# A change to a kernel

A Trainium2 kernel in Tile for eight cores. Each change is traced through the code before it is run; then its result is given, and at the end why.

## The reference

~~~python
import numpy as np
import jax
import jax.numpy as jnp
def _softmax(x, axis=-1):
    return jax.nn.softmax(x, axis=axis)
def _gelu(x):
    return jax.nn.gelu(x, approximate=True)
def _silu(x):
    return jax.nn.silu(x)
def _sigmoid(x):
    return jax.nn.sigmoid(x)
def _layernorm(x, axis=-1, eps=1e-05):
    m = jnp.mean(x, axis=axis, keepdims=True)
    v = jnp.var(x, axis=axis, keepdims=True)
    return (x - m) / jnp.sqrt(v + eps)
def _scatter_add(tgt, idx, src, axis=0):
    return tgt.at[idx].add(src)
def _segment_sum(src, seg, n):
    return jax.ops.segment_sum(src, seg, n)
kernel_name = 'mk_seq_preln_d1_jaxref_r8_125019'
def setup_float32(seed: int=0):
    np.random.seed(seed)
    _w = jnp.asarray
    def _L0_attn_setup():
        import jax, jax.numpy as jnp
        import numpy as np
        B, S, HID = (1, 256, 512)
        NH, NKV = (32, 8)
        HD = HID // NH
        GROUPS = NH // NKV
        ROPE_THETA = 10000.0
        def _rope_cos_sin(seq_len, head_dim, dtype=jnp.float32):
            inv_freq = 1.0 / ROPE_THETA ** (jnp.arange(0, head_dim, 2, dtype=jnp.float32) / head_dim)
            t = jnp.arange(seq_len, dtype=jnp.float32)
            freqs = jnp.outer(t, inv_freq)
            emb = jnp.concatenate([freqs, freqs], axis=-1)
            return (jnp.cos(emb).astype(dtype), jnp.sin(emb).astype(dtype))
        def _rotate_half(x):
            x1, x2 = jnp.split(x, 2, axis=-1)
            return jnp.concatenate([-x2, x1], axis=-1)
        def _apply_rope(x, cos, sin):
            return x * cos[None, None] + _rotate_half(x) * sin[None, None]
        key = jax.random.key(0)
        k1, k2, k3, k4, k5 = jax.random.split(key, 5)
        return {'hidden_states': jax.random.normal(k1, (B, S, HID), jnp.float32), 'Wq': jax.random.normal(k2, (NH * HD, HID), jnp.float32) * 0.02, 'Wk': jax.random.normal(k3, (NKV * HD, HID), jnp.float32) * 0.02, 'Wv': jax.random.normal(k4, (NKV * HD, HID), jnp.float32) * 0.02, 'Wo': jax.random.normal(k5, (HID, NH * HD), jnp.float32) * 0.02}
    _L0_attn_in = _L0_attn_setup()
    def _L0_ffn_setup():
        import jax, jax.numpy as jnp
        import numpy as np
        HIDDEN = 512
        INTER = 1376
        key = jax.random.key(0)
        k0, k1, k2, k3 = jax.random.split(key, 4)
        scale_h = 1.0 / np.sqrt(HIDDEN)
        scale_i = 1.0 / np.sqrt(INTER)
        return {'x': jax.random.normal(k0, (4, 32, HIDDEN), dtype=jnp.float32), 'w_gate': jax.random.normal(k1, (INTER, HIDDEN), dtype=jnp.float32) * scale_h, 'w_up': jax.random.normal(k2, (INTER, HIDDEN), dtype=jnp.float32) * scale_h, 'w_down': jax.random.normal(k3, (HIDDEN, INTER), dtype=jnp.float32) * scale_i}
    _L0_ffn_in = _L0_ffn_setup()
    _d = {'L0_attn_hidden_states': _L0_attn_in['hidden_states'], 'L0_attn_Wq': _L0_attn_in['Wq'], 'L0_attn_Wk': _L0_attn_in['Wk'], 'L0_attn_Wv': _L0_attn_in['Wv'], 'L0_attn_Wo': _L0_attn_in['Wo'], 'L0_ffn_w_gate': _L0_ffn_in['w_gate'], 'L0_ffn_w_up': _L0_ffn_in['w_up'], 'L0_ffn_w_down': _L0_ffn_in['w_down']}
    _x0 = _d['L0_attn_hidden_states']
    _d['L0_attn_hidden_states'] = jax.random.normal(jax.random.fold_in(jax.random.key(0), 1), (2, 1024, 512), dtype=_x0.dtype)
    del _x0
    return _d
def reference_float32(L0_attn_hidden_states, L0_attn_Wq, L0_attn_Wk, L0_attn_Wv, L0_attn_Wo, L0_ffn_w_gate, L0_ffn_w_up, L0_ffn_w_down):
    def _L0_attn_ref(hidden_states, Wq, Wk, Wv, Wo):
        import jax, jax.numpy as jnp
        import numpy as np
        B, S, HID = (1, 256, 512)
        NH, NKV = (32, 8)
        HD = HID // NH
        GROUPS = NH // NKV
        ROPE_THETA = 10000.0
        def _rope_cos_sin(seq_len, head_dim, dtype=jnp.float32):
            inv_freq = 1.0 / ROPE_THETA ** (jnp.arange(0, head_dim, 2, dtype=jnp.float32) / head_dim)
            t = jnp.arange(seq_len, dtype=jnp.float32)
            freqs = jnp.outer(t, inv_freq)
            emb = jnp.concatenate([freqs, freqs], axis=-1)
            return (jnp.cos(emb).astype(dtype), jnp.sin(emb).astype(dtype))
        def _rotate_half(x):
            x1, x2 = jnp.split(x, 2, axis=-1)
            return jnp.concatenate([-x2, x1], axis=-1)
        def _apply_rope(x, cos, sin):
            return x * cos[None, None] + _rotate_half(x) * sin[None, None]
        bsz, q_len, _ = hidden_states.shape
        q = (hidden_states @ Wq.T).reshape(bsz, q_len, NH, HD).transpose(0, 2, 1, 3)
        k = (hidden_states @ Wk.T).reshape(bsz, q_len, NKV, HD).transpose(0, 2, 1, 3)
        v = (hidden_states @ Wv.T).reshape(bsz, q_len, NKV, HD).transpose(0, 2, 1, 3)
        cos, sin = _rope_cos_sin(q_len, HD, hidden_states.dtype)
        q = _apply_rope(q, cos, sin)
        k = _apply_rope(k, cos, sin)
        k = jnp.repeat(k, GROUPS, axis=1)
        v = jnp.repeat(v, GROUPS, axis=1)
        scale = 1.0 / jnp.sqrt(jnp.asarray(HD, hidden_states.dtype))
        logits = jnp.einsum('bhqd,bhkd->bhqk', q, k) * scale
        causal = jnp.tril(jnp.ones((q_len, q_len), dtype=bool))
        logits = jnp.where(causal[None, None], logits, jnp.finfo(logits.dtype).min)
        attn = jax.nn.softmax(logits, axis=-1)
        out = jnp.einsum('bhqk,bhkd->bhqd', attn, v)
        out = out.transpose(0, 2, 1, 3).reshape(bsz, q_len, NH * HD)
        return out @ Wo.T
    def _L0_ffn_ref(x, w_gate, w_up, w_down):
        import jax, jax.numpy as jnp
        import numpy as np
        HIDDEN = 512
        INTER = 1376
        gate = jax.nn.silu(jnp.einsum('bsh,ih->bsi', x, w_gate))
        up = jnp.einsum('bsh,ih->bsi', x, w_up)
        return jnp.einsum('bsi,hi->bsh', gate * up, w_down)
    x = L0_attn_hidden_states
    x = x + _L0_attn_ref(_layernorm(x, axis=-1), L0_attn_Wq, L0_attn_Wk, L0_attn_Wv, L0_attn_Wo)
    x = x + _L0_ffn_ref(_layernorm(x, axis=-1), L0_ffn_w_gate, L0_ffn_w_up, L0_ffn_w_down)
    return x
_drawn_inputs = setup_float32
def setup_float32(seed=0):
    import zlib
    import numpy as np
    out = dict(_drawn_inputs(seed))
    spreads = {}
    factors = {'L0_attn_Wq': 8.0, 'L0_attn_Wk': 8.0, 'L0_attn_Wv': 2.691, 'L0_attn_Wo': 2.788}
    for name, (base, spread) in spreads.items():
        noise = np.random.default_rng([zlib.crc32(name.encode()), seed]).standard_normal(out[name].shape)
        drawn = base * np.exp(spread * noise) if base else spread * noise
        out[name] = jnp.asarray(drawn.astype(out[name].dtype))
    for name, factor in factors.items():
        out[name] = (out[name] * factor).astype(out[name].dtype)
    return out
def setup_inputs():
    return {k: jnp.asarray(v).astype(jnp.bfloat16) for k, v in setup_float32(0).items()}
def reference(**inputs):
    out = reference_float32(**{k: v.astype(jnp.float32) for k, v in inputs.items()})
    return jax.tree.map(lambda v: v.astype(jnp.bfloat16), out)
~~~

## The kernel

This version passes the check below.

~~~python
from contextlib import ExitStack
import numpy as np
import ml_dtypes
from concourse import bass, mybir
from concourse.libnrt import PhysicalAddress, get_dma_mask_from_physical, logical_to_physical_core_id
F32 = mybir.dt.float32
BF = mybir.dt.bfloat16
FP = mybir.dt.float16
I32 = mybir.dt.int32
AF = mybir.ActivationFunctionType
OP = mybir.AluOpType
AX = mybir.AxisListType
NEG = -1.0e9
GUESS = 28.0
THRESH = 0.2495
GROUPS = [list(range(8))]
def input_shard_spec():
    return {"L0_attn_hidden_states": ("core_a", None, None)}
def _tables():
    inv = 1.0 / 10000.0 ** (np.arange(0, 16, 2, dtype=np.float32) / 16.0)
    t = np.arange(1024, dtype=np.float32)
    fr = np.outer(t, inv)
    cos = np.concatenate([np.cos(fr), np.cos(fr)], -1)
    sin = np.concatenate([-np.sin(fr), np.sin(fr)], -1)
    cs = np.stack([cos, sin], 1).astype(np.float16)
    kcs = np.ascontiguousarray(cs.reshape(8, 128, 2, 16).transpose(1, 2, 0, 3))
    qcs = np.ascontiguousarray(cs.reshape(2, 128, 4, 2, 16).transpose(2, 1, 3, 0, 4))
    v = np.arange(32)
    p = np.arange(128)
    L = np.zeros((4, 128, 128), np.float32)
    for i in range(4):
        m = (4 * v[:, None] + i < p[None]) & (p[None] <= 4 * v[:, None] + i + 4)
        L[i] = np.tile(np.where(m, NEG, 0.0), (4, 1))
    R = np.tile(np.where(v[:, None] >= v[None], 1.0, 0.0), (4, 1))
    tt = np.arange(128)
    kk = np.arange(512)
    M = np.stack([np.where(kk[None] <= 4 * tt[:, None] + i, 0.0, NEG) for i in range(4)])
    pos = 4 * tt[None] + np.arange(4)[:, None]
    sh = np.select([pos < 1, pos < 2, pos < 4, pos < 8, pos < 16, pos < 32], [0.0, 6.0, 11.0, 16.0, 20.0, 24.0], GUESS) / 8.0
    G = np.stack([sh, -sh], -1).astype(np.float32)
    bf = ml_dtypes.bfloat16
    return G, kcs, qcs, L.astype(bf), R.astype(bf), M.astype(bf), np.eye(128, dtype=np.float32)
def kernel(tc, ins, outs):
    nc = tc.nc
    x = ins["L0_attn_hidden_states"]
    wq, wk, wv, wo = (ins["L0_attn_W" + s] for s in "qkvo")
    wg, wu, wd = ins["L0_ffn_w_gate"], ins["L0_ffn_w_up"], ins["L0_ffn_w_down"]
    out = outs[0]
    pid = nc.partition_id()
    own = pid % 4
    G_h, kcs_h, qcs_h, L_h, R_h, M_h, eye = _tables()
    dram = lambda a, n: nc.inline_tensor(a, name=n)
    kcs_d, qcs_d = dram(kcs_h, "kcs_d"), dram(qcs_h, "qcs_d")
    G_d = dram(G_h, "G_d")
    L_d, R_d, M_d = dram(L_h, "L_d"), dram(R_h, "R_d"), dram(M_h, "M_d")
    eyef_d = dram(eye.astype(np.float16), "eyef_d")
    eyeb_d = dram(eye.astype(ml_dtypes.bfloat16), "eyeb_d")
    with ExitStack() as es:
        sb = es.enter_context(tc.sbuf_pool(name="sb", bufs=1))
        wk_ = es.enter_context(tc.sbuf_pool(name="wk", bufs=2))
        pp = es.enter_context(tc.sbuf_pool(name="pp", bufs=4))
        sps = es.enter_context(tc.psum_pool(name="sps", bufs=3))
        spo = es.enter_context(tc.psum_pool(name="spo", bufs=1))
        spm = es.enter_context(tc.psum_pool(name="spm", bufs=1))
        def wide(dt=F32):
            return sps.tile([128, 2, 512 if dt == F32 else 1024], dt, name="S", tag="S")
        def bank(shape, dt=F32, big=False):
            if big:
                return sps.tile(shape, dt, name="S", tag="S")
            return spm.tile(shape, dt, name="mp", tag="misc")
        xT = sb.tile([128, 4, 1024], BF, name="xT")
        wkvT = sb.tile([128, 4, 256], BF, name="wkvT")
        wqT = sb.tile([128, 4, 512], BF, name="wqT")
        woT = sb.tile([128, 4, 512], BF, name="woT")
        wgT = sb.tile([128, 4, 1376], BF, name="wgT")
        wuT = sb.tile([128, 4, 1376], BF, name="wuT")
        wdT = sb.tile([128, 11, 512], BF, name="wdT")
        xo = sb.tile([128, 2, 512], BF, name="xo")
        kcs = sb.tile([128, 2, 8, 16], FP, name="kcs")
        qcs = sb.tile([128, 2, 2, 16], FP, name="qcs")
        Lm = sb.tile([128, 128], BF, name="Lm")
        Rm = sb.tile([128, 32], BF, name="Rm")
        Mk = sb.tile([128, 512], BF, name="Mk")
        idf = sb.tile([128, 128], FP, name="idf")
        idb = sb.tile([128, 128], BF, name="idb")
        onesb = sb.tile([128, 128], BF, name="onesb")
        Gs = sb.tile([128, 2, 2], F32, name="Gs")
        mhalf = sb.tile([128, 4], F32, name="mhalf")
        x0 = x[0]
        xor = x0.rearrange("(c t four) h -> t c (four h)", c=2, four=4)[:, :, bass.ds(own * 512, 512)]
        nc.vector.memset(mhalf[:], -0.5)
        nc.vector.memset(Gs[:, 1, 0:1], GUESS / 8.0)
        nc.vector.memset(Gs[:, 1, 1:2], -GUESS / 8.0)
        hot = sb.tile([128, 512], BF, name="hot")
        junk = sb.tile([128, 4], F32, name="junk")
        nc.vector.memset(onesb[:], 1.0 / 512.0)
        nc.vector.memset(hot[:], 0.0)
        nc.sync.dma_start_transpose(wkvT[:, :, 0:128], wk[:, :])
        nc.sync.dma_start_transpose(wqT[:], wq[:, :])
        nc.sync.dma_start_transpose(xT[:, :, 0:512], x0[0:512, :])
        nc.sync.dma_start_transpose(wkvT[:, :, 128:256], wv[:, :])
        nc.sync.dma_start_transpose(xT[:, :, 512:1024], x0[512:1024, :])
        nc.sync.dma_start(Mk[:], M_d.rearrange("i t k -> t i k")[:, bass.ds(own, 1), :])
        nc.sync.dma_start(Lm[:], L_d.rearrange("i t k -> t i k")[:, bass.ds(own, 1), :])
        nc.sync.dma_start(Rm[:], R_d[:])
        nc.sync.dma_start(idb[:], eyeb_d[:])
        nc.sync.dma_start_transpose(woT[:], wo[:, :])
        nc.sync.dma_start_transpose(wgT[:], wg[:, :])
        nc.sync.dma_start_transpose(wuT[:], wu[:, :])
        nc.sync.dma_start_transpose(wdT[:, 0:10, :], wd[:, 0:1280])
        nc.sync.dma_start_transpose(wdT[:, 10:11, :], wd[:, 1248:1376])
        nc.scalar.dma_start(xo[:, 0:1, :], xor[:, 0:1, :])
        nc.gpsimd.dma_start(idf[:], eyef_d[:])
        nc.gpsimd.dma_start(qcs[:], qcs_d.rearrange("i t a c d -> t i (a c d)")[:, bass.ds(own, 1), :])
        nc.gpsimd.dma_start(kcs[:], kcs_d[:])
        nc.gpsimd.dma_start(xo[:, 1:2, :], xor[:, 1:2, :])
        nc.gpsimd.dma_start(Gs[:, 0:1, :], G_d.rearrange("i t k -> t i k")[:, bass.ds(own, 1), :])
        KT = [sb.tile([128, 2, 512], FP, name=f"KT{b}") for b in range(2)]
        V = [sb.tile([128, 4, 8, 32], BF, name=f"V{b}") for b in range(2)]
        ktok = [sb.tile([128, 4, 8, 32], FP, name=f"ktok{b}") for b in range(2)]
        qtok = [sb.tile([128, 32, 32], FP, name=f"qtok{c}") for c in range(2)]
        qsel = [sb.tile([128, 2, 4, 32], FP, name=f"qsel{c}") for c in range(2)]
        for b in range(2):
            nc.vector.memset(qtok[b][:, :, 16:32], 0.0)
            nc.vector.memset(qsel[b][:, :, :, 16:32], 0.0)
            nc.vector.memset(ktok[b][:, :, :, 17:32], 0.0)
            nc.vector.memset(ktok[b][:, :, :, 16:17], 32.0)
            nc.vector.memset(V[b][:, :, :, 17:32], 0.0)
            nc.vector.memset(V[b][:, :, :, 16:17], 1.0)
        class Stats:
            def __init__(self, n, name):
                self.n = n
                self.st = sb.tile([128, n, 6], F32, name=name + "_st")
                self.mv = sb.tile([128, n, 2], F32, name=name + "_mv")
                self.rs = sb.tile([128, n], F32, name=name + "_rs")
            def bn(self, k, src):
                nc.vector.bn_stats(self.st[:, k, :], src)
            def rstd(self):
                for k in range(self.n):
                    nc.vector.bn_aggr(self.mv[:, k, :], self.st[:, k, :])
                nc.vector.tensor_scalar(self.rs[:], self.mv[:, :, 1], 1e-5, None, OP.add)
                nc.gpsimd.tensor_tensor(self.rs[:], self.rs[:], mhalf[:, 0:self.n], OP.pow)
                return self
        wC = sb.tile([128, 4, 256], FP, name="wkvC")
        def centred(a, eng):
            cs = slice(128 * a, 128 * a + 128)
            mp = wide()
            for c in range(4):
                nc.tensor.matmul(mp[:, 0, 0:128], onesb[:], wkvT[:, c, cs], start=c == 0, stop=c == 3)
            yield
            mean = mp[:, 0, 0:128]
            if eng is nc.gpsimd:
                wm = sb.tile([128, 128], F32, name="wm")
                nc.scalar.copy(wm[:], mean)
                mean = wm[:]
                yield
            eng.tensor_tensor(wC[:, :, cs], wkvT[:, :, cs], mean.unsqueeze(1).to_broadcast([128, 4, 128]), OP.subtract)
        def kv_project(b, pv, a, tiles=range(4)):
            cs = slice(128 * a, 128 * a + 128)
            for k in tiles:
                kt = 4 * b + k
                for c in range(4):
                    nc.tensor.matmul(pv[:, k, cs], xT[:, c, kt * 128:(kt + 1) * 128], wC[:, c, cs],
                                     start=c == 0 and k % 2 == 0 and (a == 0 or b == 1), stop=c == 3, skip_group_check=True)
        kraws = [sb.tile([128, 4, 8, 16], FP, name=f"kraw{b}") for b in range(2)]
        kcss = [sb.tile([128, 2, 4, 16], FP, name=f"kcs{b}") for b in range(2)]
        def kv_rope(b, eng, lo, n):
            ks = slice(lo, lo + n)
            kraw = kraws[b]
            t1 = sb.tile([128, n, 8, 16], FP, name=f"kt1{b}{lo}")
            t2 = sb.tile([128, n, 8, 16], FP, name=f"kt2{b}{lo}")
            eng.tensor_tensor(t1[:], kraw[:, ks], kcss[b][:, 0, ks, :].unsqueeze(2).to_broadcast([128, n, 8, 16]), OP.mult)
            for d, s in ((slice(0, 8), slice(8, 16)), (slice(8, 16), slice(0, 8))):
                eng.tensor_tensor(t2[:, :, :, d], kraw[:, ks, :, s], kcss[b][:, 1, ks, d].unsqueeze(2).to_broadcast([128, n, 8, 8]), OP.mult)
            eng.tensor_tensor(ktok[b][:, ks, :, 0:16], t1[:], t2[:], OP.add)
        def k_transpose(b, tp):
            for h in range(2):
                for k in range(4):
                    nc.tensor.transpose(tp[:, h, k, :], ktok[b][:, k, 4 * h:4 * h + 4, :], idf[:])
        sq = [sb.tile([128, 4, 512], BF, name=f"xsq{b}") for b in range(2)]
        krs = [sb.tile([128, 4], F32, name=f"krs{b}") for b in range(2)]
        def square(b, c, eng):
            src = xT[:, c, 512 * b:512 * b + 512]
            if eng is nc.scalar:
                nc.scalar.activation(sq[b][:, c], src, AF.Square)
            else:
                eng.tensor_tensor(sq[b][:, c], src, src, OP.mult)
        def sums(b, a, st):
            for k in range(4):
                for c in range(4):
                    src = sq[b][:, c, k * 128:(k + 1) * 128] if a else xT[:, c, 512 * b + k * 128:512 * b + (k + 1) * 128]
                    nc.tensor.matmul(st[:, b, a, k:k + 1], src, onesb[:, 0:1], start=b == 0 and a == 0 and k == 0 and c == 0, stop=c == 3, skip_group_check=True)
        def krstd(b, st):
            m, rs = sb.tile([128, 4], F32, name=f"km{b}"), krs[b]
            nc.vector.tensor_copy(m[:], st[:, b, 0, :])
            yield
            nc.vector.tensor_tensor(m[:], m[:], m[:], OP.mult)
            yield
            nc.vector.scalar_tensor_tensor(rs[:], st[:, b, 1, :], 1e-5, m[:], OP.add, OP.subtract)
            nc.gpsimd.tensor_tensor(rs[:], rs[:], mhalf[:], OP.pow)
        def kscale(b, eng):
            eng.tensor_tensor(kcss[b][:], kcs[:, :, 4 * b:4 * b + 4, :], krs[b][:].unsqueeze(1).unsqueeze(3).to_broadcast([128, 2, 4, 16]), OP.mult)
        def v_out(b, pv):
            for k in range(4):
                nc.scalar.activation(V[b][:, k, :, 0:16], pv[:, k, 128:256].rearrange("p (g d) -> p g d", d=16), AF.Identity, scale=krs[b][:, k:k + 1])
        wq5 = wqT[:].rearrange("p k (h g j d) -> p k h j g d", h=2, g=4, j=4)
        def transpose4(src, dt, idt, name, eng=None):
            tp = bank([128, 4, 128], dt)
            for k in range(4):
                nc.tensor.transpose(tp[:, k, :], src[:, k * 128:(k + 1) * 128], idt[:])
            t = wk_.tile([128, 4, 128], dt, name=name)
            (eng or nc.vector.tensor_copy)(t[:], tp[:])
            yield
            return t
        def q_norm(c, st):
            xn = wk_.tile([128, 512], FP, name="xn")
            nc.vector.tensor_scalar(xn[:], xo[:, c, :], st.mv[:, 0, 0:1], st.rs[:, 0:1], OP.subtract, OP.mult)
            return xn
        def q_project(c, xnT):
            mp = bank([128, 32, 16], F32, True)
            for h in range(2):
                for k in range(4):
                    nc.tensor.matmul(mp[:, 16 * h:16 * h + 16, :].rearrange("p (j g) d -> p j g d", g=4), xnT[:, k, :], wq5[:, k, h],
                                     start=k == 0 and h == 0, stop=k == 3, skip_group_check=True)
            return mp
        def q_out(c, mp, both=True):
            qraw = wk_.tile([128, 32, 16], FP, name="qraw")
            sq = wk_.tile([128, 32, 16], F32, name="sq")
            nc.scalar.copy(qraw[:], mp[:])
            if both:
                nc.scalar.activation(sq[:], mp[:], AF.Square)
            return qraw, sq
        def q_rope(c, qraw):
            q = qtok[c]
            t1 = wk_.tile([128, 32, 16], FP, name="qo1")
            t2 = wk_.tile([128, 32, 16], FP, name="qo2")
            nc.vector.tensor_tensor(t1[:], qraw[:], qcs[:, 0, c, :].unsqueeze(1).to_broadcast([128, 32, 16]), OP.mult)
            yield
            for d, s in ((slice(0, 8), slice(8, 16)), (slice(8, 16), slice(0, 8))):
                nc.vector.tensor_tensor(t2[:, :, d], qraw[:, :, s], qcs[:, 1, c, d].unsqueeze(1).to_broadcast([128, 32, 8]), OP.mult)
                yield
            nc.vector.tensor_tensor(q[:, :, 0:16], t1[:], t2[:], OP.add)
        def q_back(c, sq):
            q, big = qtok[c], c == 0
            n2 = wk_.tile([128, 32], F32, name="n2")
            top = wk_.tile([128, 1], F32, name="top")
            sel = wk_.tile([128, 32], F32, name="sel")
            qs = wk_.tile([128, 2, 4, 64], FP, name="qs")
            nc.vector.tensor_reduce(n2[:], sq[:], AX.X, OP.add)
            nc.vector.tensor_reduce(top[:], n2[:], AX.X, OP.max)
            yield
            nc.vector.scalar_tensor_tensor(qs[:].rearrange("p h j (g d) -> p (h j g) d", d=16), n2[:].unsqueeze(2).to_broadcast([128, 32, 16]), top[:],
                                           q[:, :, 0:16], OP.is_ge, OP.mult)
            nc.vector.tensor_tensor(qs[:, :, 0:2], qs[:, :, 0:2], qs[:, :, 2:4], OP.add)
            nc.vector.tensor_tensor(qsel[c][:, :, :, 0:16], qs[:, :, 0].rearrange("p h (g d) -> p h g d", d=16),
                                    qs[:, :, 1].rearrange("p h (g d) -> p h g d", d=16), OP.add)
            nc.vector.tensor_scalar(sel[:], n2[:], top[:], None, OP.is_ge)
            yield
            tp = bank([128, 2, 128], FP)
            for h in range(2):
                nc.tensor.transpose(tp[:, h, :], qsel[c][:, h], idf[:])
            pass
            qsT = wk_.tile([128, 2, 128], FP, name="qsT")
            nc.vector.tensor_copy(qsT[:], tp[:])
            yield
            mx = wk_.tile([128, 2], F32, name="smx")
            for kb in range(c + 1):
                if kb:
                    yield
                S = bank([128, 512], F32)
                for h in range(2):
                    nc.tensor.matmul(S[:], qsT[:, h, :], KT[kb][:, h, :], start=h == 0, stop=h == 1)
                if kb == c:
                    tr = wk_.tile([128, 512], BF, name="trash")
                    nc.vector.tensor_tensor_reduce(tr[:], S[:], Mk[:], 1.0, NEG * 4, OP.add, OP.max, mx[:, kb:kb + 1])
                else:
                    nc.vector.tensor_reduce(mx[:, kb:kb + 1], S[:], AX.X, OP.max)
            if c == 1:
                nc.vector.tensor_tensor(mx[:, 0:1], mx[:, 0:1], mx[:, 1:2], OP.max)
            nc.vector.tensor_scalar(mx[:, 0:1], mx[:, 0:1], -1.0 / 32.0, Gs[:, c, 0:1], OP.mult, OP.add)
            nc.vector.tensor_scalar(q[:, :, 16], sel[:], mx[:, 0:1], Gs[:, c, 1:2], OP.mult, OP.add)
            yield
            return (yield from q_transpose(c, False))
        def q_transpose(c, big):
            q = qtok[c]
            QT = wk_.tile([128, 2, 4, 128], FP, name="QT")
            tp = bank([128, 2, 4, 128], FP, big)
            for h in range(2):
                for j in range(4):
                    nc.tensor.transpose(tp[:, h, j, :], q[:, 16 * h + 4 * j:16 * h + 4 * j + 4, :], idf[:])
            for h in range(2):
                nc.vector.tensor_copy(QT[:, h], tp[:, h])
            yield
            return QT
        fl = sb.tile([128, 2, 2, 4, 4], F32, name="fl")
        def flag():
            mn = sb.tile([128, 1], BF, name="flm")
            bad = sb.tile([1, 1], I32, name="flb")
            nc.vector.tensor_reduce(mn[:], fl[:].rearrange("p c h j g -> p (c h j g)"), AX.X, OP.min)
            yield
            mp = bank([1, 1], F32, True)
            nc.tensor.matmul(mp[:], mn[:], onesb[:, 0:1], start=True, stop=True)
            nc.vector.tensor_scalar(bad[:], mp[:], THRESH, None, OP.is_lt)
            yield
            return nc.values_load(bad[0:1, 0:1], min_val=0, max_val=1)
        def true_max(c):
            q = qtok[c]
            nc.vector.memset(q[:, :, 16:17], 0.0)
            QT = run(q_transpose(c, True))
            ml = sb.tile([128, c + 1, 32], F32, name=f"ml{c}")
            for hd in range(32):
                h, j, gg = hd // 16, hd // 4 % 4, hd % 4
                r = slice(32 * gg, 32 * gg + 32)
                for kb in range(c + 1):
                    S = bank([128, 512], F32, True)
                    nc.tensor.matmul(S[:], QT[r, h, j, :], KT[kb][r, h, :], start=True, stop=True, tile_position=(32 * gg, 0), skip_group_check=True)
                    tr = wk_.tile([128, 512], BF, name="trash")
                    if kb == c:
                        nc.vector.tensor_tensor_reduce(tr[:], S[:], Mk[:], 1.0, NEG * 4, OP.add, OP.max, ml[:, kb, hd:hd + 1])
                    else:
                        nc.vector.tensor_reduce(ml[:, kb, hd:hd + 1], S[:], AX.X, OP.max)
            if c == 1:
                nc.vector.tensor_tensor(ml[:, 0, :], ml[:, 0, :], ml[:, 1, :], OP.max)
            nc.vector.tensor_scalar(q[:, :, 16], ml[:, 0, :], -1.0 / 32.0, None, OP.mult)
            return run(q_transpose(c, True))
        class Attention:
            def __init__(self, c, QT, checked=True):
                self.c, self.QT, self.checked = c, QT, checked
                self.A = wk_.tile([128, 32, 16], FP, name="A")
                self.P = {}
                self.rounds = [(h, kt) for h in range(2) for kt in range(4 * c + 4)]
            def W(self, kt):
                return 128 - max(0, 32 * (kt - 4 * self.c))
            def scores(self, h, kt, warm=0):
                W, QT = self.W(kt), self.QT
                diag = kt >= 4 * self.c
                S2 = [wide() for _ in range(2)]
                for _ in range(warm):
                    nc.tensor.matmul(S2[0][:, 0, :], onesb[:], hot[:], start=True, stop=True, skip_group_check=True)
                for m in range(2 if diag else 1):
                    for gg in range(4):
                        r = slice(32 * gg, 32 * gg + 32)
                        Sv = S2[gg // 2][:, gg % 2, 0:4 * W].rearrange("p (j w) -> p j w", w=W)
                        if m == 0:
                            nc.tensor.matmul(Sv, KT[kt // 4][r, h, (kt % 4) * 128:(kt % 4 + 1) * 128], QT[r, h, :, 128 - W:128],
                                             start=True, stop=not diag, tile_position=(32 * gg, 0), skip_group_check=True)
                        else:
                            nc.tensor.matmul(Sv[:, :, 0:32], Lm[r, :], Rm[r, :].unsqueeze(1).to_broadcast([32, 4, 32]),
                                             start=False, stop=True, tile_position=(32 * gg, 0), skip_group_check=True)
                P = pp.tile([128, 4, 512], BF, name="P")
                self.P[h, kt] = P
                for gp in range(2):
                    nc.scalar.activation(P[:, 2 * gp:2 * gp + 2, 0:4 * W], S2[gp][:, :, 0:4 * W], AF.Exp, scale=0.25)
            def values(self, h, kt):
                W = self.W(kt)
                if kt == 0:
                    self.O = spo.tile([128, 4, 128], F32, name="O")
                P = self.P.pop((h, kt))
                last = kt == 4 * self.c + 3
                for gg in range(4):
                    nc.tensor.matmul(self.O[32 * gg:32 * gg + 32, :, 128 - W:128], V[kt // 4][:, kt % 4, 4 * h + gg, :],
                                     P[:, gg, 0:4 * W].rearrange("p (j w) -> p j w", w=W),
                                     start=kt == 0, stop=last, tile_position=(0, 32 * gg), skip_group_check=True)
                if last:
                    self.Os = wk_.tile([128, 4, 128], BF, name="Os")
                    if self.c == 1 and h == 1:
                        nc.scalar.copy(self.Os[:], self.O[:])
                    else:
                        nc.vector.tensor_copy(self.Os[:], self.O[:])
                    return self.normalise(h, self.Os, self.checked)
            def normalise(self, h, Os, checked=True):
                tp = bank([128, 4, 4, 32], BF)
                for j in range(4):
                    nc.tensor.transpose(tp[:, j, :, :], Os[:, j, :], idb[:])
                pass
                rl = wk_.tile([128, 4, 4], F32, name="rl")
                nc.vector.reciprocal(rl[:], tp[:, :, :, 16])
                if checked:
                    t = wk_.tile([128, 4, 4], F32, name="rlc")
                    nc.gpsimd.tensor_scalar(t[:], rl[:], 1.0e26, None, OP.is_le)
                    nc.gpsimd.tensor_scalar(fl[:, self.c, h], rl[:], 1.0e-30, None, OP.is_ge)
                    nc.gpsimd.tensor_tensor(fl[:, self.c, h], fl[:, self.c, h], t[:], OP.mult)
                nc.vector.tensor_tensor(self.A[:, 16 * h:16 * h + 16, :].rearrange("p (g j) d -> p j g d", j=4),
                                        tp[:, :, :, 0:16], rl[:].unsqueeze(3).to_broadcast([128, 4, 4, 16]), OP.mult)
                yield
        ys = [Stats(1, f"sy{c}") for c in range(2)]
        def rest(c, A, yo, tail):
            y = sb.tile([128, 512], F32, name=f"y{c}")
            yn = sb.tile([128, 512], FP, name=f"yn{c}")
            yield from rest_a(c, A, y, yn, tail)
            yield
            if not tail:
                yield
            yield from rest_b(c, y, yn, yo, tail)
        def rest_a(c, A, y, yn, tail):
            AT = yield from transpose4(A[:].rearrange("p h d -> p (h d)"), FP, idf, "AT")
            mp = bank([128, 512], F32, tail)
            if tail:
                nc.tensor.matmul(mp[:], idb[:], xo[:, c, :], start=True, stop=False)
            for k in range(4):
                nc.tensor.matmul(mp[:], AT[:, k, :], woT[:, k, :], start=k == 0 and not tail, stop=k == 3)
            st = ys[c]
            if tail:
                yield
                st.bn(0, mp[:])
                nc.scalar.copy(y[:], mp[:])
                st.rstd()
                yield
            else:
                nc.vector.tensor_tensor(y[:], mp[:], xo[:, c, :], OP.add)
                st.bn(0, y[:])
            if not tail:
                st.rstd()
            mv, rs = st.mv, st.rs
            nc.vector.tensor_scalar(yn[:], y[:], mv[:, 0, 0:1], rs[:, 0:1], OP.subtract, OP.mult)
            yield
        def rest_b(c, y, yn, yo, tail):
            ynT = yield from transpose4(yn, FP, idf, "ynT", nc.scalar.copy if tail else None)
            hT = wk_.tile([128, 11, 128], BF, name="hT")
            if not tail:
                nc.vector.memset(wdT[0:32, 10, :], 0.0)
            def gate_up(t0, n):
                busy[0] = True
                if tail:
                    S = wide()
                    gp, up = (S[:, i, 0:n * 128].rearrange("p (m t) -> p m t", t=128) for i in range(2))
                else:
                    S = bank([128, 4, 128])
                    gp, up = S[:, 0:n], S[:, 2:2 + n]
                for w, ps in ((wgT, gp), (wuT, up)):
                    for m in range(n):
                        s = 1248 if t0 + m == 10 else (t0 + m) * 128
                        for k in range(4):
                            nc.tensor.matmul(ps[:, m, :], w[:, k, s:s + 128], ynT[:, k, :],
                                             start=k == 0 and m == 0 and (tail or w is wgT), stop=k == 3, skip_group_check=True)
                return n, gp, up
            def act(t0, n, gp, up):
                th = wk_.tile([128, 4, 128], BF, name="th")
                nc.scalar.activation(th[:, 0:n, :], gp, AF.Tanh, scale=0.5 if tail else 1.0)
                if tail:
                    a = wk_.tile([128, 4, 128], BF, name="sgb")
                    u = wk_.tile([128, 4, 128], BF, name="sgu")
                    nc.scalar.activation(u[:, 0:n, :], up, AF.Copy, scale=0.5)
                    nc.vector.scalar_tensor_tensor(a[:, 0:n, :], th[:, 0:n, :], 1.0, gp, OP.add, OP.mult)
                    nc.vector.tensor_tensor(hT[:, t0:t0 + n, :], a[:, 0:n, :], u[:, 0:n, :], OP.mult)
                else:
                    a = wk_.tile([128, 4, 128], BF, name="sgb")
                    nc.vector.scalar_tensor_tensor(a[:, 0:n, :], th[:, 0:n, :], 1.0, gp, OP.add, OP.mult)
                    nc.vector.tensor_tensor(hT[:, t0:t0 + n, :], a[:, 0:n, :], up, OP.mult)
            if tail:
                parts = [(t0, gate_up(t0, n)) for t0, n in ((0, 4), (4, 4), (8, 2), (10, 1))]
                for t0, p in parts:
                    act(t0, *p)
                for h in range(2):
                    mp = bank([128, 256], F32, h == 1)
                    hs = slice(256 * h, 256 * h + 256)
                    for m in range(11):
                        nc.tensor.matmul(mp[:], hT[:, m, :], wdT[:, m, hs], start=m == 0, stop=m == 10)
                    nc.vector.tensor_tensor(yo[c][:, hs], mp[:], y[:, hs], OP.add)
                    yield
                return
            else:
                last = None
                for t0 in range(0, 11, 2):
                    n, gp, up = gate_up(t0, min(2, 11 - t0))
                    gu = wk_.tile([128, 2, 2, 128], BF, name="gu")
                    nc.vector.tensor_scalar(gu[:, 0, 0:n], gp, 0.5, None, OP.mult)
                    nc.vector.tensor_copy(gu[:, 1, 0:n], up)
                    if last:
                        act(*last)
                    last = (t0, n, gu[:, 0, 0:n], gu[:, 1, 0:n])
                    yield
                act(*last)
                yield
            mp = bank([128, 512], F32, True)
            for m in range(11):
                nc.tensor.matmul(mp[:], hT[:, m, :], wdT[:, m, :], start=m == 0, stop=m == 10)
                if m in (3, 6, 8, 10):
                    yield
            nc.vector.tensor_tensor(yo[c][:], mp[:], y[:], OP.add)
        yo = [sb.tile([128, 512], BF, name=f"yo{c}") for c in range(2)]
        rc = [sb.tile([128, 8, 512], BF, name=f"rc{c}") for c in range(2)]
        def send(cc, c, hs, k):
            dv = out.rearrange("b (c t i) h -> c t b i h", c=2, i=4)[c]
            for arm in tc.SwitchCoreId([mybir.EngineType.Pool, mybir.EngineType.SP], n=128):
                base = arm.logical - arm.logical % 8
                me = arm.logical % 8
                phys = [logical_to_physical_core_id(base + r, 0, trn_type="TRN2") for r in range(8)]
                masks = [get_dma_mask_from_physical(phys[r], phys[0]) for r in range(8)]
                if me:
                    pa = PhysicalAddress.from_phys(phys[0])
                    cc.remote_dma(rc[c][:, me, hs], yo[c][:, hs], remote_sem=cc.sems[k], pid=pa.pnc, routing_id=pa.rid, dma_engine_mask=masks[me])
                else:
                    cc.wait_entry_barrier(synchronizes=[rc[c][:, :, hs]])
                    nc.sync.dma_start(out=dv[:, 0, 0, hs], in_=yo[c][:, hs])
                    cc.wait_inc(cc.sems[k], sum(bin(masks[r]).count("1") for r in range(1, 8)), acquire=[rc[c][:, :, hs]])
                    nc.sync.dma_start(out=dv[:, 0, 1:4, hs], in_=rc[c][:, 1:4, hs])
                    nc.sync.dma_start(out=dv[:, 1, :, hs], in_=rc[c][:, 4:8, hs])
        def run(g):
            while True:
                try:
                    next(g)
                except StopIteration as e:
                    return e.value
        class Filler:
            def __init__(self):
                self.q, self.out, self.urgent, self.held = [], {}, [], None
            def add(self, key, g):
                self.q.append((key, g))
            def step(self):
                if not self.q and not self.urgent:
                    return False
                if self.urgent and not self.held:
                    self.q.insert(0, (None, self.urgent.pop(0)))
                key, g = self.q[0]
                try:
                    self.held = next(g)
                except StopIteration as e:
                    self.out[key] = e.value
                    self.q.pop(0)
                    self.held = None
                return True
            def drain(self):
                while self.step():
                    pass
        ENG = {mybir.EngineType.PE, mybir.EngineType.Activation, mybir.EngineType.DVE, mybir.EngineType.Pool}
        def heat(n, big=False):
            warm = bank([128, 512], F32, True) if big else spo.tile([128, 512], F32, name="O")
            for _ in range(n):
                nc.tensor.matmul(warm[:], onesb[:], hot[:], start=True, stop=True, skip_group_check=True)
        sx0, sx1 = Stats(1, "sx0"), Stats(1, "sx1")
        def side1(qb):
            next(qb)
            yield
            next(qb)
            yield
            tp = bank([128, 2, 4, 128], FP)
            k_transpose(1, tp)
            nc.vector.tensor_copy(KT[1][:], tp[:].rearrange("p h k t -> p h (k t)"))
            yield
            return (yield from qb)
        es.enter_context(tc.manual_schedule(engines=ENG))
        if True:
            heat(8)
            nc.scalar.activation(junk[:], mhalf[:], AF.Exp)
            sx0.bn(0, xo[:, 0, :])
            sx0.rstd()
            w = centred(0, nc.vector)
            next(w)
            run(w)
            xn0 = q_norm(0, sx0)
            heat(2)
            xnT0 = run(transpose4(xn0, FP, idf, "xnT"))
            heat(1)
            mp0 = q_project(0, xnT0)
            sx1.bn(0, xo[:, 1, :])
            sx1.rstd()
            qraw0, sq0 = q_out(0, mp0)
            xn1 = q_norm(1, sx1)
            for c in range(3):
                square(0, c, nc.vector)
            square(0, 3, nc.scalar)
            heat(2)
            pv0 = wide()[:].rearrange("p a (b n) -> p (a b) n", n=256)
            kv_project(0, pv0, 0)
            nc.scalar.copy(kraws[0][:].rearrange("p k g d -> p k (g d)"), pv0[:, :, 0:128])
            st = spo.tile([128, 2, 2, 4], F32, name="O")
            sums(0, 0, st)
            sums(0, 1, st)
            w = centred(1, nc.gpsimd)
            next(w)
            tp1 = bank([128, 4, 128], FP)
            for k in range(4):
                nc.tensor.transpose(tp1[:, k, :], xn1[:, k * 128:(k + 1) * 128], idf[:])
            wm = next(w)
            xnT1 = wk_.tile([128, 4, 128], FP, name="xnT")
            nc.scalar.copy(xnT1[:], tp1[:])
            qr, ks = q_rope(0, qraw0), krstd(0, st)
            next(qr)
            next(ks)
            next(qr)
            next(ks)
            next(qr)
            run(ks)
            run(qr)
            run(w)
            pv1 = wide()[:].rearrange("p a (b n) -> p (a b) n", n=256)
            kv_project(1, pv1, 0)
            sums(1, 0, st)
            mp1 = q_project(1, xnT1)
            for c in range(4):
                square(1, c, nc.scalar)
            nc.scalar.copy(kraws[1][:].rearrange("p k g d -> p k (g d)"), pv1[:, :, 0:128])
            qb = q_back(0, sq0)
            next(qb)
            kscale(0, nc.vector)
            kv_rope(0, nc.vector, 0, 4)
            next(qb)
            qraw1, sq1 = q_out(1, mp1, False)
            tp = sps.tile([128, 2, 4, 128], FP, name="S", tag="S")
            k_transpose(0, tp)
            nc.scalar.copy(KT[0][:, 0], tp[:, 0].rearrange("p k t -> p (k t)"))
            nc.vector.tensor_copy(KT[0][:, 1], tp[:, 1].rearrange("p k t -> p (k t)"))
            nc.scalar.activation(sq1[:], mp1[:], AF.Square)
            kv_project(0, pv0, 1, (0, 1))
            next(qb)
            kv_project(0, pv0, 1, (2, 3))
            v_out(0, pv0)
            qr = q_rope(1, qraw1)
            next(qr)
            next(qr)
            next(qb)
            sums(1, 1, st)
            pv1 = wide()[:].rearrange("p a (b n) -> p (a b) n", n=256)
            kv_project(1, pv1, 1)
            ks = krstd(1, st)
            next(ks)
            next(qr)
            next(ks)
            run(ks)
            kscale(1, nc.gpsimd)
            kv_rope(1, nc.gpsimd, 0, 4)
            run(qr)
            QT0 = run(qb)
            v_out(1, pv1)
            qb1 = q_back(1, sq1)
            next(qb1)
            next(qb1)
        fill = Filler()
        busy = [False]
        lag = []
        def values():
            att, h, kt = lag.pop(0)
            return att.values(h, kt)
        def attend(att, fill):
            for h, kt in att.rounds:
                att.scores(h, kt, 0 if busy[0] else 2 if att.c else 1)
                busy[0] = False
                lag.append((att, h, kt))
                g = values() if len(lag) > 2 else None
                fill.step()
                if g is not None:
                    fill.urgent.append(g)
        att0 = Attention(0, QT0)
        fill.add("QT1", side1(qb1))
        attend(att0, fill)
        while "QT1" not in fill.out:
            fill.step()
        with ExitStack() as es2:
            if True:
                nc.vector.memset(rc[0][0:1, 0, 0:1], 0.0)
                cc = es2.enter_context(tc.collective(replica_groups=GROUPS, shared_outs=[rc[0][:], rc[1][:]], sems=3))
                att1 = Attention(1, fill.out["QT1"])
                def side0():
                    yield
                    yield
                    yield from rest(0, att0.A, yo, False)
                fill.add("r0", side0())
                attend(att1, fill)
                while lag:
                    g1 = values()
                heat(1, True)
                fill.step()
                run(g1)
                fill.step()
                y = sb.tile([128, 512], F32, name="y1")
                yn = sb.tile([128, 512], FP, name="yn1")
                ra = rest_a(1, att1.A, y, yn, True)
                ld = flag()
                next(ld)
                next(ra)
                tc.mark_branch_hint_location("slow", hint="LikelyTaken")
                next(ld)
                fill.step()
                next(ra)
                fill.step()
                bad = run(ld)
                heat(8, True)
                next(ra)
                fill.drain()
                run(ra)
                with tc.If(bad, preferred_fallthrough_block=True, label="slow"):
                    for c in range(2):
                        att = Attention(c, true_max(c), False)
                        for rd in att.rounds:
                            att.scores(*rd)
                            g = att.values(*rd)
                            if g is not None:
                                run(g)
                        if c == 0:
                            run(rest(0, att.A, yo, False))
                        else:
                            run(rest_a(1, att.A, y, yn, False))
                rb = rest_b(1, y, yn, yo, True)
                next(rb)
                send(cc, 0, slice(0, 512), 0)
                next(rb)
                send(cc, 1, slice(0, 256), 1)
                run(rb)
                send(cc, 1, slice(256, 512), 2)
~~~

## The check

Each version is built for the chip and then run in the instruction-level simulator with its race detector on. The run must end, and the outputs must be finite and agree with the reference within bounds. A version can fail by a data race, a semaphore race, a deadlock, NaN or inf, wrong values, a read of memory that it has not written, or a refusal by the build. The simulator fills memory that was never written with NaN and refuses most reads of bytes that still belong to an earlier tile. Tile gives a tile its slot at its first write; tiles of one tag take their slots in the order in which the code first writes them, while other ready work may be reordered; a deadlock over slots is found when the kernel is built. The race detector takes semaphore waits and drains, with what follows from them, as order. Queue order serves between TensorE's matmuls and transposes, except in the row-tile case below; on another engine it does not order a compute instruction's write after an earlier compute instruction's read, whatever the distance. It also counts as data races, when nothing orders them, two engines on one PSUM bank and 32-partition quadrant, reads included; two matmuls from different row tiles of one tiling mode into one bank and quadrant; and two Pool instructions in which different Q7 cores both read or both write the same 16 partitions, the cores being counted from each operand's start partition. A wait on an engine's compute instruction covers its earlier compute instructions. Most reads of SBUF or PSUM bytes last written under another tensor's name are refused, padding included.

## Change 1, to the kernel above

~~~diff
--- before.py
+++ after.py
@@ -201,6 +201,10 @@
         def kscale(b, eng):
             eng.tensor_tensor(kcss[b][:], kcs[:, :, 4 * b:4 * b + 4, :], krs[b][:].unsqueeze(1).unsqueeze(3).to_broadcast([128, 2, 4, 16]), OP.mult)
         def v_out(b, pv):
+            if b:
+                rb = krs[b][:].unsqueeze(2).unsqueeze(3).to_broadcast([128, 4, 8, 16])
+                nc.vector.tensor_tensor(V[b][:, :, :, 0:16], pv[:, :, 128:256].rearrange("p k (g d) -> p k g d", d=16), rb, OP.mult)
+                return
             for k in range(4):
                 nc.scalar.activation(V[b][:, k, :, 0:16], pv[:, k, 128:256].rearrange("p (g d) -> p g d", d=16), AF.Identity, scale=krs[b][:, k:k + 1])
         wq5 = wqT[:].rearrange("p k (h g j d) -> p k h j g d", h=2, g=4, j=4)
@@ -328,29 +332,30 @@
                 self.c, self.QT, self.checked = c, QT, checked
                 self.A = wk_.tile([128, 32, 16], FP, name="A")
                 self.P = {}
+                self.ready = 0
                 self.rounds = [(h, kt) for h in range(2) for kt in range(4 * c + 4)]
             def W(self, kt):
                 return 128 - max(0, 32 * (kt - 4 * self.c))
-            def scores(self, h, kt, warm=0):
+            def scores(self, h, kt, gp, warm=0):
                 W, QT = self.W(kt), self.QT
                 diag = kt >= 4 * self.c
-                S2 = [wide() for _ in range(2)]
+                S = wide()
                 for _ in range(warm):
-                    nc.tensor.matmul(S2[0][:, 0, :], onesb[:], hot[:], start=True, stop=True, skip_group_check=True)
+                    nc.tensor.matmul(S[:, 0, :], onesb[:], hot[:], start=True, stop=True, skip_group_check=True)
                 for m in range(2 if diag else 1):
-                    for gg in range(4):
+                    for a in range(2):
+                        gg = 2 * gp + a
                         r = slice(32 * gg, 32 * gg + 32)
-                        Sv = S2[gg // 2][:, gg % 2, 0:4 * W].rearrange("p (j w) -> p j w", w=W)
+                        Sv = S[:, a, 0:4 * W].rearrange("p (j w) -> p j w", w=W)
                         if m == 0:
                             nc.tensor.matmul(Sv, KT[kt // 4][r, h, (kt % 4) * 128:(kt % 4 + 1) * 128], QT[r, h, :, 128 - W:128],
                                              start=True, stop=not diag, tile_position=(32 * gg, 0), skip_group_check=True)
                         else:
                             nc.tensor.matmul(Sv[:, :, 0:32], Lm[r, :], Rm[r, :].unsqueeze(1).to_broadcast([32, 4, 32]),
                                              start=False, stop=True, tile_position=(32 * gg, 0), skip_group_check=True)
-                P = pp.tile([128, 4, 512], BF, name="P")
-                self.P[h, kt] = P
-                for gp in range(2):
-                    nc.scalar.activation(P[:, 2 * gp:2 * gp + 2, 0:4 * W], S2[gp][:, :, 0:4 * W], AF.Exp, scale=0.25)
+                if gp == 0:
+                    self.P[h, kt] = pp.tile([128, 4, 512], BF, name="P")
+                nc.scalar.activation(self.P[h, kt][:, 2 * gp:2 * gp + 2, 0:4 * W], S[:, :, 0:4 * W], AF.Exp, scale=0.25)
             def values(self, h, kt):
                 W = self.W(kt)
                 if kt == 0:
@@ -382,7 +387,10 @@
                     nc.gpsimd.tensor_tensor(fl[:, self.c, h], fl[:, self.c, h], t[:], OP.mult)
                 nc.vector.tensor_tensor(self.A[:, 16 * h:16 * h + 16, :].rearrange("p (g j) d -> p j g d", j=4),
                                         tp[:, :, :, 0:16], rl[:].unsqueeze(3).to_broadcast([128, 4, 4, 16]), OP.mult)
-                yield
+                self.ready += 1
+                if False:
+                    yield
+        down_next = [False]
         ys = [Stats(1, f"sy{c}") for c in range(2)]
         def rest(c, A, yo, tail):
             y = sb.tile([128, 512], F32, name=f"y{c}")
@@ -472,10 +480,12 @@
                     yield
                 act(*last)
                 yield
+                down_next[0] = True
+                yield
             mp = bank([128, 512], F32, True)
             for m in range(11):
                 nc.tensor.matmul(mp[:], hT[:, m, :], wdT[:, m, :], start=m == 0, stop=m == 10)
-                if m in (3, 6, 8, 10):
+                if m in (2, 5, 10):
                     yield
             nc.vector.tensor_tensor(yo[c][:], mp[:], y[:], OP.add)
         yo = [sb.tile([128, 512], BF, name=f"yo{c}") for c in range(2)]
@@ -628,38 +638,40 @@
             next(qb1)
         fill = Filler()
         busy = [False]
-        lag = []
-        def values():
-            att, h, kt = lag.pop(0)
-            return att.values(h, kt)
-        def attend(att, fill):
-            for h, kt in att.rounds:
-                att.scores(h, kt, 0 if busy[0] else 2 if att.c else 1)
-                busy[0] = False
-                lag.append((att, h, kt))
-                g = values() if len(lag) > 2 else None
-                fill.step()
-                if g is not None:
-                    fill.urgent.append(g)
         att0 = Attention(0, QT0)
         fill.add("QT1", side1(qb1))
-        attend(att0, fill)
-        while "QT1" not in fill.out:
-            fill.step()
         with ExitStack() as es2:
             if True:
-                nc.vector.memset(rc[0][0:1, 0, 0:1], 0.0)
-                cc = es2.enter_context(tc.collective(replica_groups=GROUPS, shared_outs=[rc[0][:], rc[1][:]], sems=3))
-                att1 = Attention(1, fill.out["QT1"])
                 def side0():
-                    yield
-                    yield
+                    while att0.ready < 2:
+                        yield
                     yield from rest(0, att0.A, yo, False)
-                fill.add("r0", side0())
-                attend(att1, fill)
-                while lag:
-                    g1 = values()
-                heat(1, True)
+                att, att1, done = att0, None, None
+                att0.scores(*att0.rounds[0], 0)
+                for n in range(8 + 16):
+                    rd = att.rounds[n % 8 if n < 8 else n - 8]
+                    att.scores(*rd, 1, 0 if busy[0] or n < 8 else 1)
+                    busy[0] = False
+                    this = (att, rd)
+                    if n == 7:
+                        while "QT1" not in fill.out:
+                            fill.step()
+                        nc.vector.memset(rc[0][0:1, 0, 0:1], 0.0)
+                        cc = es2.enter_context(tc.collective(replica_groups=GROUPS, shared_outs=[rc[0][:], rc[1][:]], sems=3))
+                        att = att1 = Attention(1, fill.out["QT1"])
+                        fill.add("r0", side0())
+                    if n < 23:
+                        att.scores(*att.rounds[n + 1 if n < 7 else n - 7], 0, 0 if n < 7 else 1)
+                    g = done[0].values(*done[1]) if done else None
+                    done = this
+                    if n < 23:
+                        fill.step()
+                    if g is not None:
+                        fill.urgent.append(g)
+                g1 = att1.values(*done[1])
+                heat(2, True)
+                while not down_next[0]:
+                    fill.step()
                 fill.step()
                 run(g1)
                 fill.step()
@@ -675,15 +687,16 @@
                 next(ra)
                 fill.step()
                 bad = run(ld)
-                heat(8, True)
                 next(ra)
                 fill.drain()
+                heat(10, True)
                 run(ra)
                 with tc.If(bad, preferred_fallthrough_block=True, label="slow"):
                     for c in range(2):
                         att = Attention(c, true_max(c), False)
                         for rd in att.rounds:
-                            att.scores(*rd)
+                            for gp in range(2):
+                                att.scores(*rd, gp)
                             g = att.values(*rd)
                             if g is not None:
                                 run(g)
~~~

### Trace

1. Hunks in order.
 - `v_out`: for b=1, one VectorE `tensor_tensor` replaces four ScalarE activations. It reads `pv` (tag "S", two banks) and `krs[1]`, and writes `V[1]`.
 - `Attention`: `scores` takes `gp`, allocates one `wide()` (tag "S") per half, and creates `P` (pool `pp`) only at gp 0. A `ready` counter is added.
 - `normalise`: the yield becomes unreachable and `ready` is incremented.
 - `rest_b`: `down_next` is set, one yield is added, and the down-projection yields become m in (2, 5, 10).
 - Main loop: `attend` and `lag` go; one 24-trip loop crosses both chunks, with `tc.collective` entered at n=7.
 - Tail: `heat` moves and changes size. The slow path calls `scores` twice per round.

2. `v_out(1, pv1)`. `pv1` is `wide()[:].rearrange("p a (b n) -> p (a b) n", n=256)`, shape [128,4,256], so `pv[:, :, 128:256]` rearranges to [128,4,8,16]. `rb` is [128,4] unsqueezed to [128,4,1,1] and broadcast to the same shape. The output `V[1][:, :, :, 0:16]` matches. There are three free dims per operand, as in the `kv_rope` products. Is a PSUM input beside an SBUF input legal? The Trainium skill's PSUM page allows VectorE one tensor input from PSUM, and here only `pv` lies there. The output is bf16 in SBUF, so the 4-byte PSUM write rule does not apply. The four k slices cover two adjacent banks; the Trainium skill's advanced-details page says one instruction may read several PSUM banks.

3. Who writes the inputs? `run(ks)` ends with the Pool `OP.pow` on `krs[1]`, traced before `v_out(1, pv1)`; `kv_project(1, pv1, 1)` is also traced earlier. Both are tile accesses, so Tile emits the waits. Column 16 of `V[1]` keeps its memset 1.0, since only 0:16 is written. No PE write to `pv1` follows.

4. Row tiles in `scores`. With gp=1, a=0 gives gg=2 (rows 64..95) into `S[:, 0]`, and a=1 gives gg=3 into `S[:, 1]`. Each half is 512 fp32, one 2 KiB bank, so the two row tiles never share a bank. The mask matmul with `start=False` uses the same row tile and bank as its m=0 partner, so queue order serves. The warm matmuls write `S[:, 0, :]` with the full 128 rows. Do they clash with row tile 64 in that bank? They are of a different tiling mode, and the rule names different row tiles of one mode. The next `start=True` overwrites their values over 4*W columns, and the activation reads only 0:4*W. For a diagonal tile with W=32, 128 columns are written and 128 read.

5. Slot reuse of "S". Could row tile 64 follow row tile 0 in one bank with nothing between? Each score tile is read by its own Exp before release, so the next matmul in that slot waits for an ACT read that itself waited for the PE.

6. The loop, run by hand. Before it: rounds[0] gp 0.
 - n=0: rounds[0] gp 1, rounds[1] gp 0, no values.
 - n=1: rounds[1] gp 1, rounds[2] gp 0, values(rounds[0]).
 - n=7: rounds[7] gp 1 of att0; `this` holds att0 before `att = att1`; then att1.rounds[0] gp 0 from index n-7=0; values(att0 rounds[6]).
 - n=8: index n-8=0, so att1.rounds[0] gp 1, then rounds[1] gp 0; values(att0 rounds[7]).
 - n=22: rounds[14] gp 1, rounds[15] gp 0.
 - n=23: rounds[15] gp 1, values(rounds[14]); afterwards `att1.values(*done[1])` takes rounds[15].
Every half is scored once, and both halves of a P precede its values call.

7. Slots of `pp`: at trip n, P(n+1) is created before P(n-1) is popped. Three are live, against bufs=4. Each `scores` call uses one "S" tile completely before the next, so the loop itself never retains one. `O` has one slot: values(att0 rounds[4]) comes at n=5, after the `Os` copy traced at n=4; att1's first at n=9, after the copy at n=8.

8. Does the filler finish QT1? `qb1` was advanced twice. Steps n=0..4 reach its third yield, its fourth, the KT[1] copy, its fifth, and the yield in `q_transpose`. At n=4 values(rounds[3]) returns a normaliser, which n=5 runs as urgent. n=6 returns QT1, so the `while` at n=7 falls through. `KT[1]` is written before `kb == 1` reads it and before att1's kt=4.

9. Can `while att0.ready < 2` or `while not down_next[0]` spin for ever? The second att0 normaliser is queued at n=8 and runs at n=9, making `ready` 2. `rest` starts at n=10: yields at 10, 11, 12, 13, then the `ynT` transpose at 14. Gate-up parts fall at 15, 16, 18, 19, 20, 21, with n=17 spent on att1's first-half normaliser. n=22 does the last `act`, and n=23 takes no step. The `while` after the loop steps once, sets the flag and exits. Had the flag been set earlier the loop would simply be skipped.

10. Is `normalise` still a generator? `if False: yield` keeps it one, so the first `next` runs it whole and raises StopIteration; `Filler.step` pops it and `run(g)` returns. Its misc tile is read before any other misc tile is written, and the other fillers read their misc tiles before yielding.

11. Tail tiles under "S": `heat(2, True)` has no later access. The down `mp` is written at m 0..2, then 3..5 after `run(g1)`. `flag`'s `mp` is read before its yield. The filler writes m 6..10. `rest_a`'s `mp` is allocated by `next(ra)`. The next `fill.step()` adds `mp` into `yo[0]`. At most three are live with three slots. The later `heat(10, True)` comes after `rest_a`'s `mp` was read by bn and copied.

12. Flag inputs: `fl` for c=0 is written at n=5 and 9, c=1 h=0 at n=17, and h=1 by `run(g1)`, all before `next(ld)`. `att1.A` is complete before `next(ra)`. `fill.drain()` still precedes the `If`, so `yo[0]` is ready for `send`.

13. The collective is entered after the `rc[0]` memset, as before, and `send` is untouched. What entering it emits is not printed; the old text also entered it with attention work outstanding. In the slow path `scores(*rd, 0)` and `scores(*rd, 1)` fill P before `values`; `down_next` is defined before `rest`, and `run` takes the extra yields.

14. Weighing: no fault found. The riskiest new access is the half-round score tile with its warm matmul under row tile 0 or 64; `Sv = S[:, a, 0:4 * W]` keeps the row tiles in separate banks. The riskiest schedule point is `while not down_next[0]`, closed by `down_next[0] = True` in the non-tail branch. The forecast is a pass, with some doubt over the collective entered mid-loop.

Verdict before the run: it passes the check (chance of passing: 86 in 100).

### Result

The version passed the check.

## Why change 1 passed

A near version produced NaN or inf:

~~~text
concourse.bass_interp.WorkerFailure: Worker process crashed during simulation: 1 (exit code 1), 2 (exit code 1), 3 (exit code 1), 4 (exit code 1), 5 (exit code 1), 6 (exit code 1), 7 (exit code 1), 8 (exit code 1)
Worker 1 raised bass_rust.NonfiniteError: mp_756 has 32768 nan elements, 50%
(The other workers' errors are in this exception's `raised`, and on stderr.)
~~~

From that version to this one:

~~~diff
--- before.py
+++ after.py
@@ -333,4 +333,5 @@
                 self.A = wk_.tile([128, 32, 16], FP, name="A")
                 self.P = {}
+                self.ready = 0
                 self.rounds = [(h, kt) for h in range(2) for kt in range(4 * c + 4)]
             def W(self, kt):
@@ -387,5 +388,7 @@
                 nc.vector.tensor_tensor(self.A[:, 16 * h:16 * h + 16, :].rearrange("p (g j) d -> p j g d", j=4),
                                         tp[:, :, :, 0:16], rl[:].unsqueeze(3).to_broadcast([128, 4, 4, 16]), OP.mult)
-                yield
+                self.ready += 1
+                if False:
+                    yield
         down_next = [False]
         ys = [Stats(1, f"sy{c}") for c in range(2)]
@@ -641,5 +644,6 @@
             if True:
                 def side0():
-                    yield
+                    while att0.ready < 2:
+                        yield
                     yield from rest(0, att0.A, yo, False)
                 att, att1, done = att0, None, None
~~~

The easiest place to break was the first-chunk tail, which reads all of `att0.A` through `transpose4`. Heads 16 to 31 of `A` are written only when the body of `normalise` for h=1 runs. `values(rounds[7])` merely creates that generator at n=8, and `fill.urgent.append(g)` follows that trip's `fill.step()`, so the body cannot run before n=9. The line that keeps this right is `while att0.ready < 2:`. Counted from `self.ready += 1`, the value is 1 after n=5 and 2 after n=9; `rest` starts at n=10.

The near version had a single `yield` there. `r0` took it in n=7's step and entered `rest` at n=8, one trip before the write. The four transposes of `transpose4` fill `bank([128, 4, 128], dt)`, 65536 elements. Columns 256 to 511 of `A`, that is k=2 and 3, were unwritten: 32768 elements, the 50% in "mp_756 has 32768 nan elements, 50%". The message names no instruction, but the next `mp` that `att0.A` reaches sums over all four k with `woT` and would be NaN throughout, so the half-NaN `mp` is the one these transposes fill.

The deciding rule comes from the code: a generator's write exists only once it is stepped, and Tile orders only accesses already traced. That the simulator fills never-written memory with NaN is its stated rule.

On a chip. No chip run of this version is shown, and a pass in the simulator leaves that open.

The trace in hindsight. The forecast was right. Step 9 decided it: the second att0 normaliser runs at n=9, `ready` becomes 2, and `rest` starts at n=10, which recounts correctly. It asked this only as a question of spinning for ever; step 12 checks `fl` and `att1.A`, and no step says who writes the second half of `att0.A` before `transpose4` reads it. Step 14 accordingly names the half-round score tile and `down_next` as the main risks and misses the place where a near version broke.

Step 13 rested on unprinted lines about entering the collective; the pass settles that doubt for this build in the simulator.

To carry over. When a change interleaves generator-driven work, find the trip at which the producer's body is actually stepped, not the one that creates it, and check that the consumer is gated on that completion rather than on a count of yields.
